# A change to a kernel

A Trainium2 kernel in raw Bass. Each change is traced through the code before it is run; then its result is given, and at the end why.

## The inputs

From the reference program:

~~~python
kernel_name = 'mk_flamingo_gated_d1_seqx_r4_4389c5'
~~~

The reference program's inputs, by name, type and shape:

~~~text
x: float32 [8, 256, 256]
ctx_1024: float32 [8, 256, 256]
mask_BxS2_bf1: bool [8, 256]
mask_BxSxS2_bf1: bool [8, 256, 256]
g_xattn: float32 [1]
g_ffn: float32 [1]
L0_xattn_Wq: float32 [256, 256]
L0_xattn_Wk: float32 [256, 256]
L0_xattn_Wv: float32 [256, 256]
L0_xattn_Wo: float32 [256, 256]
L0_xattn_bo: float32 [256]
L0_ffn_clip_x: float32 [1]
L0_ffn_clip_down: float32 [1]
L0_ffn_w_gate: float32 [704, 256]
L0_ffn_w_up: float32 [704, 256]
L0_ffn_w_down: float32 [256, 704]
~~~

## The kernel

This version passes the check below. Parts that the changes do not touch are left out, as marked.

~~~python
from contextlib import ExitStack
import concourse.bass as bass
from concourse import mybir
P = 128
ALU = mybir.AluOpType
ACT = mybir.ActivationFunctionType
AX = mybir.AxisListType
F32 = mybir.dt.float32
BF16 = mybir.dt.bfloat16
U8 = mybir.dt.uint8
I8 = mybir.dt.int8
MAGIC = 12582912.0
QMAX = 127.0
MASKED = 1e30
EPS = 1e-5
class Chain:
    def __init__(self, engine, sem):
        self.engine, self.sem, self.base, self.n = engine, sem, 0, 0
# ... lines 19 to 24 left out
    def step(self, instruction):
        self.then(instruction)
        self.wait()
    def loop(self, i, per_iteration):
        self.before = self.base + self.n
# ... lines 30 to 34 left out
def flamingo_block(nc, x, ctx_in, mask_rows, mask_full, g_xattn, g_ffn, Wq, Wk, Wv, Wo, bo,
                   clip_x, clip_down, w_gate, w_up, w_down, out):
    B, S, E = x.shape
    I = w_gate.shape[0]
    H = 16
    D = E // H
    EC = E // P
    QC = S // P
    NT = B * QC
    T = B * S
    IC = -(-I // P)
# ... lines 46 to 49 left out
    KR = 6 * D
    KM = KR + 2
    HH = H // 2
    NB = S // 32
    NCH = 4
    CW = T // NCH
    CT = CW // P
# ... lines 57 to 71 left out
    SCALE = float(D) ** -0.5
    assert E == 2 * P and S == 2 * P and D == 16 and CW == 512
# ... lines 74 to 77 left out
    with ExitStack() as stack:
        def sb(name, shape, dt=F32):
            return stack.enter_context(nc.sbuf_tensor(name, shape, dt))
        def pb(name, shape, dt=F32):
            return stack.enter_context(nc.psum_tensor(name, shape, dt))
        def sem(name):
            return stack.enter_context(nc.semaphore(name))
        x_rows = sb("x_rows", [P, NT, E])
        w_t = sb("w_t", [P, 4, EC, E])
        v_all = sb("v_all", [P, NT, E])
# ... lines 88 to 97 left out
        ident_f = sb("ident_f", [P, P])
        ident_b = sb("ident_b", [P, P], BF16)
        ones_f = sb("ones_f", [P, P])
        tg_bo = sb("tg_bo", [P, E])
        wd_scale = sb("wd_scale", [P, E])
# ... lines 103 to 106 left out
        rec = sb("rec", [P, 2, NB])
        stats1 = sb("stats1", [P, 2, QC, 6])
        mv1 = sb("mv1", [P, 2, QC, 2])
# ... lines 110 to 120 stand in the diff
        mask_all = sb("mask_all", [P, 1])
        full_rows = sb("full_rows", [P, 1], mybir.dt.int32)
        pad_u8 = sb("pad_u8", [NT, P], U8)
# ... lines 124 to 129 left out
        w_scale = sb("w_scale", [P, 2 * IC + EC])
        w_inv = sb("w_inv", [P, 2 * IC + EC])
        w_scale_x = sb("w_scale_x", [P, 2 * IC])
# ... lines 133 to 136 left out
        k_st = big[:, words:2 * words].bitcast(BF16).rearrange("p (a h s) -> p a h s", a=2, h=H)
# ... lines 138 to 153 left out
        turned = part(2 * S, True).rearrange("p (g j r) -> p g j r", g=2, j=NB)
        att = part(S).rearrange("p (j g d) -> p j g d", j=NB, g=2)
        att_t = part(2 * EC * S).rearrange("p (a c s) -> p a c s", a=2, c=EC)
# ... lines 157 to 162 stand in the diff
        up_scaled = part(CW)
        h_int = wgu_rows[:].rearrange("p g c e -> p (g c e)").bitcast(I8).rearrange(
            "p (b c t) -> p b c t", b=B, c=IC)
# ... lines 166 to 168 left out
        bank_a = pb("bank_a", [P, 3, 512])
        bank_b = pb("bank_b", [P, 4, 512])
        bank_o = pb("bank_o", [P, 512])
        bank_m = bank_a[:, 2]
        spare = (bank_o, bank_m)
# ... lines 174 to 181 left out
        idents, consts, ones_rows = sem("idents"), sem("consts"), sem("ones_rows")
# ... lines 183 to 187 left out
        stats_done, rstd_done, xn_ready = sem("stats_done"), sem("rstd_done"), sem("xn_ready")
# ... lines 189 to 196 left out
        diag_ready, diag_done, wd_scale_ready = sem("diag_ready"), sem("diag_done"), sem("wd_scale_ready")
# ... lines 198 to 201 left out
        pv_done, turn_done = sem("pv_done"), sem("turn_done")
# ... lines 203 to 205 left out
        out_scaled_done = sem("out_scaled_done")
        means_done, hat_done = sem("means_done"), sem("hat_done")
        row_done = sem("row_done")
# ... lines 209 to 214 stand in the diff
        pad_zero, h_scale_ready = sem("pad_zero"), sem("h_scale_ready")
        h_int_ready, hq_ready = sem("h_int_ready"), sem("hq_ready")
        down_done, y_scaled, x2_stored = sem("down_done"), sem("y_scaled"), sem("x2_stored")
        out_last, summed, row_sum, stored_act = sem("out_last"), sem("summed"), sem("row_sum"), sem("stored_act")
        dve_chain, pool_chain = sem("dve_chain"), sem("pool_chain")
        G, CLIP, TG, EXPC, SIG = (scal[:, n:n + 2] for n in (0, 2, 4, 6, 8))
        AMAX, S_X, INV_X, HMAX, S_H, INV_H, OUT_S, PSUM_, PALL, TMP, TMP2 = (scal[:, n:n + 1] for n in range(10, 21))
        block = stack.enter_context(nc.Block())
        def tiles(b):
            return slice(QC * b, QC * b + QC) if isinstance(b, int) else bass.ds(b * QC, QC)
        def tile(t):
            return slice(t, t + 1) if isinstance(t, int) else bass.ds(t, 1)
# ... lines 227 to 230 left out
        def ring_bank(b, what):
            return bank_a[:, ring_of(b).index(what) % 3]
        def ring_free(b, what, known):
            ring = ring_of(b)
            i = ring.index(what)
            while True:
# ... lines 237 to 249 left out
                if before and before[0] == "out" and known >= (1, 2, 1)[before[1]]:
                    return out_scaled_done, QC * b + (-1, -2, 0)[before[1]]
# ... lines 252 to 270 left out
        def alone(engine):
            engine.sem_inc(carrier, 1)
# ... lines 273 to 277 left out
        def _(sp):
# ... lines 279 to 311 left out
            def max_rows(b, p, half):
                sp.wait_ge(mp_done, 2 * b + half + 1)
                for k in range(2):
                    sp.dma_start(q_st[KR + k:KR + k + 1, p, HH * half:HH * half + HH],
                                 max_parts[:, half, k]).then_inc(max_in[half], 16)
            for b in range(B):
# ... lines 318 to 330 left out
                if 2 <= b <= 5:
                    first, half = divmod(b - 2, 2)
                    sp.wait_ge(parts_out[first], 32)
                    stack_load(first, first, 2 * half)
                    stack_load(first, first, 2 * half + 1)
            def step(b, p, i=None, ahead=True, after=True):
                max_rows(b, p, 1)
                if isinstance(b, int) and b < 2:
                    sp.wait_ge(parts_out[p], 16 + 16 * B // 2)
                for quarter in range(4):
                    if quarter == 2 and ahead:
                        max_rows(b + 1, 1 - p, 0)
                    if after:
                        sp.wait_ge(s_done, H * b + 4 * quarter + 4)
                        stack_load(b + 2, p, quarter)
# ... lines 346 to 350 left out
            sp.wait_ge(scale_ready, 1)
# ... lines 352 to 363 left out
        def _(pool):
            chain = Chain(pool, pool_chain)
            pool.memset(ident_f[:], 0.0).then_inc(idents, 1)
            pool.memset(ident_b[:], 0.0).then_inc(idents, 1)
            pool.wait_ge(idents, 2)
# ... lines 369 to 392 stand in the diff
            def lo_parts(b, p):
                for w in range(2):
                    pool.wait_ge(mid_done, 2 * b + w + 1)
                    pool.tensor_tensor(parts[:, p, w, LO[w]], resid[:, p, w], parts[:, p, w, MID[w]],
                                       ALU.subtract).then_inc(lo_done, 1)
# ... lines 398 to 404 stand in the diff
                chain.loop(i, 10)
                project(i * 2, 0)
# ... lines 407 to 410 left out
            for f in range(EC):
                for k in range(EC):
                    cols = slice(k * P, (k + 1) * P)
                    done = pool.tensor_copy(w_rows[:, 0, f, cols].rearrange("p (n g d) -> p n g d", n=4, g=2),
                                            w_rows[:, 3, f, cols].rearrange("p (g n d) -> p n g d", g=2, n=4))
            done.then_inc(wo_ordered, 1)
            def v_copy(b, p):
                alone(pool)
                pool.tensor_copy(v_cur[:, p, :, :, 0:D],
                                 v_all[:, tiles(b)].rearrange("p c (h d) -> p c h d", h=H)).then_inc(v_ready, 1)
            def max_split(b, half):
                pool.wait_ge(mf_done, 2 * b + half + 1)
                alone(pool)
                chain.step(pool.tensor_copy(max_parts[:, half, 0], max_f[:, half]))
                pool.tensor_tensor(max_parts[:, half, 1], max_f[:, half], max_parts[:, half, 0],
                                   ALU.subtract).then_inc(mp_done, 1)
            def second_rstd(b, p):
                pool.wait_ge(means_done, b + 1)
                alone(pool)
                rstd(newton[:, 2], mv2_now[:, p, :, 1], newton[:, 0], newton[:, 1], rs2[:, tiles(b)]).then_inc(rs2_ready, 1)
            def hat(b, p):
                pool.wait_ge(v_ready, b + 1)
                chain.step(pool.tensor_scalar(minus_mean[:, p], mv2_now[:, p, :, 0], -1.0, 0.0, ALU.mult, ALU.add))
                pool.wait_ge(rs2_ready, b + 2)
                for c in range(QC):
                    t = tile(b * QC + c)
                    done = pool.tensor_scalar(v_all[:, t].squeeze(1), x_rows[:, t].squeeze(1), minus_mean[:, p, c:c + 1],
                                              rs2[:, t], ALU.add, ALU.mult)
                done.then_inc(hat_done, 1)
            def residual(b, c):
                pool.wait_ge(x_res_ready, b + 1)
                pool.wait_ge(out_scaled_done, QC * b + c + 1)
                t = tile(b * QC + c)
                pool.tensor_tensor(x_rows[:, t].squeeze(1), x_rows[:, t].squeeze(1), out_scaled[:, c], ALU.add
                                   ).then_inc(x2_done, 1)
            def scale_heads(b, pair):
# ... lines 447 to 449 left out
                pool.tensor_tensor(att[:].rearrange("p j g d -> p g j d"), turned[:, :, :, 0:D],
                                   rec[:].unsqueeze(3).to_broadcast([P, 2, NB, D]), ALU.mult).then_inc(scaled_done, 1)
            def add_bias(b):
                pool.tensor_tensor(x_rows[:, tiles(b)], x_rows[:, tiles(b)],
                                   tg_bo[:].unsqueeze(1).to_broadcast([P, QC, E]), ALU.add
                                   ).then_inc(x_res_ready, 1)
            def step(b, p):
                if b:
                    pool.wait_ge(max_in[1], 32 * b)
                max_split(b, 1)
                if b >= 3:
                    hat(b - 3, 1 - p)
                if b:
                    scale_heads(b - 1, 1)
                    pool.wait_ge(pv_done, GROUPS * b)
                v_copy(b + 1, 1 - p)
                if b >= 2:
                    residual(b - 2, 1)
                add_bias(b)
                pool.wait_ge(max_in[0], 32 * (b + 1))
                max_split(b + 1, 0)
                if b:
                    residual(b - 1, 0)
                scale_heads(b, 0)
                if 2 <= b < B - 2:
                    second_rstd(b - 2, p)
# ... lines 476 to 484 left out
            pool.wait_ge(v_stored, B + 1)
            for b in range(B - 1):
# ... lines 487 to 505 stand in the diff
            pool.wait_ge(pad_zero, 2)
            def over_scale(n):
                pool.tensor_scalar(x_int[:, n].rearrange("p t e -> p (t e)"), hats(n), INV_X, 0.0, ALU.mult, ALU.add
# ... lines 509 to 515 stand in the diff
                for m, c in enumerate(POOL_CHUNKS):
                    pool.wait_ge(silu_done, n * IC + c + 4)
                    pool.wait_ge(up_copied, 2 * n + m + 2)
                    pool.tensor_tensor(h_all[:, c, n * CW:(n + 1) * CW], up_scaled[:], silu[:, 1], ALU.mult
                                       ).then_inc(pool_h_done, 1)
            pool.wait_ge(x2_stored, 16 * ONTO)
            for b in range(ONTO):
                pool.wait_ge(y_scaled, b + 5)
                pool.dma_start(out_dram[:, tiles(b)], v_all[:, tiles(b)], accum_op=ALU.add).then_inc(summed, 16)
            for b in range(ONTO, B - 1):
                pool.wait_ge(y_scaled, b + 5)
                pool.tensor_tensor(x_rows[:, tiles(b)], x_rows[:, tiles(b)], v_all[:, tiles(b)], ALU.add
                                   ).then_inc(row_sum, 1)
        @block.scalar
        def _(act):
# ... lines 531 to 535 left out
            def weight_copy(n):
                act.wait_ge(w_tr, n + 1)
                src = spare[n % 2][:].rearrange("p (c f) -> p c f", c=EC)
                if n < 2:
                    for c in range(EC):
                        done = act.activation(w_t[:, n, c].rearrange("p (d h) -> p d h", d=D),
                                              src[:, c].rearrange("p (h d) -> p d h", d=D), ACT.Copy)
                else:
                    done = act.activation(w_t[:, n], src, ACT.Copy)
                done.then_inc(w_ready, 1)
            def xt_copy(b, p):
                act.wait_ge(xt_done, b + 1)
                act.activation(xn_t[:, p], bank_b[:, p], ACT.Copy).then_inc(xn_t_ready, 1)
            def project(b, p, j, ahead=True, pieces=(0, 0, 0), middle=None, first=None):
                for w, done in enumerate((q_done, k_done)):
# ... lines 551 to 553 left out
                    act.activation(parts[:, p, w, HI[w]], bank_a[:, w], ACT.Copy).then_inc(hi_done, 1)
# ... lines 555 to 560 left out
                for w in range(2):
                    act.wait_ge(res_done, 2 * b + w + 3)
                    act.activation(parts[:, p, w, MID[w]], resid[:, p, w], ACT.Copy).then_inc(mid_done, 1)
# ... lines 564 to 577 left out
            def max_copy(b, half, start=False):
                act.wait_ge(mt_done, 2 * b + half + 1)
                if not start:
                    act.wait_ge(mp_done, 2 * b + half - 1)
                src = bank_m if start and not half else ring_bank(b - 1 + half, "max_tr" if half else "next_max_tr")
                act.activation(max_f[:, half], src[0:HH, 0:S], ACT.Copy).then_inc(mf_done, 1)
# ... lines 584 to 586 left out
            def round_weights(first, last):
                if last > first:
                    act.wait_ge(w_scaled, 1)
                for rows, whole, n, r in weight_pieces[first:last]:
                    act.activation(whole, rows, ACT.Copy, scale=w_inv[0:r, n:n + 1]).then_inc(w_rounded, 1)
            def widen_weights(whole, to, rounded):
                act.wait_ge(w_rounded, rounded)
                act.activation(to, whole, ACT.Copy).then_inc(w_whole, 1)
# ... lines 595 to 619 left out
            act.activation(EXPC, CLIP, ACT.Exp, scale=-1.0).then_inc(tanhs, 1)
# ... lines 621 to 626 left out
            def exp(b, h):
# ... lines 628 to 630 left out
                act.activation(probabilities(h), ring_bank(b, ("exp", h)).rearrange("p (c s) -> p c s", c=QC), ACT.Exp,
                               scale=SCALE).then_inc(exp_done, 1)
            def scaled_out(b, c, bank):
# ... lines 634 to 637 left out
                act.activation(out_scaled[:, c], bank[:, 0:E], ACT.Copy, scale=gate_x[:, t:t + 1]
                               ).then_inc(out_scaled_done, 1)
            def ffn_weights(n):
                act.wait_ge(wq_tr, n + 1)
                bank = bank_b[:, n % 2].bitcast(BF16)
                if n < 9:
                    c = 2 * (n - 6)
                    w = 2 if n < 8 else 1
                    act.activation(wd_t[:, c:c + w], bank[:, 0:w * E].rearrange("p (c e) -> p c e", c=w),
                                   ACT.Copy).then_inc(wq_ready, 1)
                else:
                    act.activation(wd_t[0:ILAST, IC - 1], bank[0:ILAST, 0:E], ACT.Copy).then_inc(wq_ready, 1)
# ... lines 650 to 656 left out
            def step(b, p, ahead=True):
                if b == 0:
                    act.wait_ge(parts_out[0], 16 + 16 * B // 2)
                for h in range(H):
                    exp(b, h)
                    for what, of, _ in at_head(ACT_AT if ahead else ACT_LAST, h, b, p, b, ahead):
                        other(what, b, of, b == 0)
                    weights_beside(b, h)
            for b in range(7):
                step(b, b % 2)
            step(7, 1, ahead=False)
# ... lines 668 to 673 stand in the diff
            for c in range(QC):
                t = (B - 1) * QC + c
# ... lines 676 to 688 stand in the diff
            def silus(n, copy=True):
                for c in range(IC):
                    u = n * IC + c
# ... lines 692 to 694 left out
                    act.activation(silu[0:r, c % 3], bank_b[0:r, c % 3], ACT.Silu,
                                   scale=w_scale_x[0:r, c:c + 1]).then_inc(silu_done, 1)
                    if c in POOL_CHUNKS:
                        act.wait_ge(up_done, u + 1)
                        act.activation(up_scaled[:], bank_a[:, 0], ACT.Copy, scale=w_scale_x[:, IC + c:IC + c + 1]
# ... lines 700 to 708 stand in the diff
            act.wait_ge(h_scale_ready, 1)
            act.activation(h_int[:, 0, :, P:S], h_all[:, :, P:S], ACT.Copy, scale=INV_H).then_inc(h_int_ready, 1)
            for b in range(1, B):
                act.activation(h_int[:, b], h_all[:, :, b * S:(b + 1) * S], ACT.Copy, scale=INV_H
# ... lines 713 to 717 left out
        def _(dve):
# ... lines 719 to 725 left out
            def stats(b, p, j):
                dve.wait_ge(x_in[p], j * 16 + 16)
                alone(dve)
                for c in range(QC):
                    chain.then(dve.bn_stats(stats1[:, p, c], x_rows[:, tile(b * QC + c)]))
                chain.wait()
                alone(dve)
# ... lines 733 to 738 stand in the diff
                    done = dve.tensor_scalar(xn[:, p, c], x_rows[:, tile(b * QC + c)].squeeze(1),
                                             mv1[:, p, c, 0:1], rs1[:, p, c:c + 1], ALU.subtract, ALU.mult)
                done.then_inc(xn_ready, 1)
# ... lines 742 to 744 left out
            def maxima(b, p, h, bank):
                dve.wait_ge(a_done, H * b + h + 1)
                dve.tensor_reduce(neg_max[:, p, :, h], bank.rearrange("p (c s) -> p c s", c=QC),
                                  axis=AX.X, op=ALU.max, negate=True).then_inc(max_done, 1)
            def residue(b, p, w):
                dve.wait_ge(hi_done, 2 * b + w + 1)
                dve.tensor_tensor(resid[:, p, w], bank_a[:, w], parts[:, p, w, HI[w]], ALU.subtract
# ... lines 752 to 761 left out
            def mask_sums(n):
                dve.wait_ge(mask_in, 16)
                t = bass.ds(n * (NT // 4), NT // 4)
                chain.then(dve.tensor_reduce(mask_sum[:, t], mask_u8[:, t], axis=AX.X, op=ALU.add))
            def weight_amax(g):
                dve.wait_ge(ffn_w_in, 80)
                chain.then(dve.tensor_reduce(w_amax[:, bass.ds(g * IC, IC - 1)], wgu_rows[:, tile(g), 0:IC - 1].squeeze(1),
                                             axis=AX.X, op=ALU.max, apply_absolute_value=True))
                chain.then(dve.tensor_reduce(w_amax[0:ILAST, bass.ds(g * IC + (IC - 1), 1)],
                                             wgu_rows[0:ILAST, tile(g), IC - 1].squeeze(1),
                                             axis=AX.X, op=ALU.max, apply_absolute_value=True))
# ... lines 773 to 778 stand in the diff
            normalise(1, 1)
            stats(2, 0, 1)
# ... lines 781 to 795 left out
            dve.tensor_reduce(mask_all[:], mask_sum[:], axis=AX.X, op=ALU.min).then_inc(all_ready, 1)
# ... lines 797 to 801 left out
            dve.tensor_scalar(tg_bo[:], tg_bo[:], TG[:, 0:1], None, ALU.mult).then_inc(tg_ready, 1)
            chain.step(dve.tensor_scalar(EXPC, EXPC, 1.0, None, ALU.add))
            chain.then(dve.reciprocal(SIG, EXPC))
            chain.step(dve.reciprocal(poison[:], poison[:]))
            chain.step(dve.tensor_scalar(poison[:], poison[:], 0.0, None, ALU.mult))
            dve.tensor_reduce(PSUM_, poison[:], axis=AX.X, op=ALU.add).then_inc(poison_sum, 1)
            dve.tensor_scalar(gate_x[:], poison[:], TG[:, 0:1], None, ALU.add).then_inc(gate_ready, 1)
            chain.step(dve.tensor_reduce(w_amax[:, 2 * IC:], wd_rows[:], axis=AX.X, op=ALU.max, apply_absolute_value=True))
            chain.step(dve.tensor_scalar(w_scale[:], w_amax[:], 1.0 / QMAX, None, ALU.mult))
            dve.reciprocal(w_inv[:], w_scale[:]).then_inc(w_scaled, 1)
# ... lines 812 to 823 left out
            def turn(b, pair, g=slice(0, 2)):
# ... lines 825 to 828 left out
                done.then_inc(turn_done, 1)
            def reciprocals(b, pair, g=slice(0, 2), turns=1, own=False):
                dve.wait_ge(turn_done, 2 * b + pair + turns)
# ... lines 832 to 848 left out
            def residual(b):
                dve.wait_ge(x_res_ready, b + 1)
                for c in range(QC):
                    t = b * QC + c
                    dve.wait_ge(wo_done, QC * b + c + 1)
                    dve.scalar_tensor_tensor(x_rows[:, t], bank_b[:, 2 + c, 0:E], gate_x[:, t:t + 1],
                                             x_rows[:, t], ALU.mult, ALU.add).then_inc(x2_done, 1)
# ... lines 856 to 859 left out
            def row_means(b, p):
                chain.wait()
                if not (isinstance(b, int) and b == 0):
                    dve.wait_ge(hat_done, b)
# ... lines 864 to 866 left out
                done.then_inc(means_done, 1)
            def row_maxima(b):
                dve.wait_ge(hat_done, b + 2)
                dve.tensor_reduce(row_max[:, tiles(b)], v_all[:, tiles(b)], axis=AX.X, op=ALU.max,
                                  apply_absolute_value=True).then_inc(row_done, 1)
            def last_row_maxima():
                dve.wait_ge(means_done, B)
# ... lines 874 to 878 left out
                dve.tensor_reduce(row_max[:, tiles(B - 1)], v_all[:, tiles(B - 1)], axis=AX.X, op=ALU.max, apply_absolute_value=True
                                  ).then_inc(row_done, 1)
# ... lines 881 to 905 left out
            def step(b, p, known=B):
                for h in range(H):
                    for what, of, q in at_head(DVE_AT, h, b, p, known):
                        other(what, of, q)
                    maxima(b + 1, 1 - p, h, bank_b[:, h % 4])
            def groups(b, pair, g=slice(0, 2), turns=1):
# ... lines 912 to 918 left out
            def last_step():
# ... lines 920 to 934 left out
                groups(B - 1, 1, slice(0, 1))
                row_maxima(B - 3)
                groups(B - 1, 1, slice(1, 2), 2)
# ... lines 938 to 940 left out
                statistics(B - 1)
            for b in range(B - 1):
# ... lines 943 to 957 stand in the diff
            dve.reciprocal(INV_X, S_X).then_inc(scale_ready, 1)
            dve.wait_ge(scale_ready, 1)
            def whole_x(n, t=slice(0, CT)):
                dve.tensor_copy(xq_b[:, n, t], x_int[:, n, t]).then_inc(xq_ready, 1)
            def quantise_ahead():
# ... lines 963 to 973 stand in the diff
            up_banks = (bank_b[:, 3], bank_a[:, 0], bank_a[:, 1])
            def h_maximum(n, c):
# ... lines 976 to 980 left out
                chain.then(dve.tensor_reduce(h_max[0:r, tile(u)], h_all[0:r, c, bass.ds(n * CW, CW)], axis=AX.X, op=ALU.max,
                                             apply_absolute_value=True))
            def products(n, first=False):
                for c, maxima_of in zip(DVE_CHUNKS, ((), (0,), (2, 1), (3,))):
# ... lines 985 to 987 left out
                    dve.scalar_tensor_tensor(h_all[0:r, c, bass.ds(n * CW, CW)], up_banks[c % 3][0:r],
                                             w_scale_x[0:r, IC + c:IC + c + 1], silu[0:r, c % 3],
                                             ALU.mult, ALU.mult).then_inc(h_done, 1)
# ... lines 991 to 1000 left out
            dve.tensor_reduce(TMP2, h_max[:], axis=AX.X, op=ALU.max).then_inc(amax_part, 1)
            dve.wait_ge(amax_spread, 2)
            chain.step(dve.tensor_reduce(HMAX, bank_m[:, 0:P], axis=AX.X, op=ALU.max))
            chain.step(dve.tensor_scalar(S_H, HMAX, SIG[:, 1:2], 1.0 / QMAX, ALU.mult, ALU.mult))
# ... lines 1005 to 1007 left out
            chain.step(dve.tensor_scalar(h_int[:, 0, :, 0:P], h_all[:, :, 0:P], INV_H, None, ALU.mult))
            dve.tensor_copy(hq[:, :, 0:P], h_int[:, 0, :, 0:P]).then_inc(hq_ready, 1)
            def whole(b):
                dve.wait_ge(h_int_ready, b + 1)
                t = slice(b * S + (P if b == 0 else 0), (b + 1) * S)
# ... lines 1013 to 1028 left out
            for c in range(QC):
# ... lines 1030 to 1032 left out
                dve.tensor_tensor(x_rows[:, t], x_rows[:, t], v_all[:, t], ALU.add).then_inc(out_last, 1)
        @block.tensor
        def _(pe):
            mm, tr = nc.tensor.matmul, nc.tensor.transpose
# ... lines 1037 to 1061 left out
            def max_tr(b, p, half, to, used):
                if used:
                    pe.wait_ge(*used)
                pe.wait_ge(max_done, H * b + HH * (half + 1))
# ... lines 1066 to 1068 left out
            def early_scores(h, masked):
# ... lines 1070 to 1078 left out
                for c in range(QC):
                    to = bank_b[:, h % 4, c * S:(c + 1) * S]
# ... lines 1081 to 1084 left out
            def project(b, p, j, ahead=True, between=None, first=None):
                for w, (src, ready, done) in enumerate(((xn_t, xn_t_ready, q_done), (ctx_t, ctx_t_ready, k_done))):
                    pe.wait_ge(ready, b + 1)
                    pe.wait_ge(res_done, 2 * b + w + 1)
                    for f in range(EC):
                        for k in range(EC):
                            last = mm(bank_a[:, w, f * S:(f + 1) * S], w_t[:, w, k, f * P:(f + 1) * P],
                                      src[:, p, k * S:(k + 1) * S], start=(k == 0), stop=(k == EC - 1))
                        if f == EC - 1:
                            last.then_inc(done, 1)
# ... lines 1095 to 1099 left out
                for c in range(QC):
                    for k in range(EC):
                        last = mm(bank_o[:, c * E:(c + 1) * E], ctx_t[:, p, k * S + c * P:k * S + (c + 1) * P],
                                  w_t[:, 2, k], start=(k == 0), stop=(k == EC - 1))
                    if c == QC - 1:
                        last.then_inc(v_done, 1)
# ... lines 1106 to 1138 left out
            def ffn_weights(n):
# ... lines 1140 to 1142 left out
                bank = bank_b[:, n % 2].bitcast(BF16)
# ... lines 1144 to 1163 left out
            def attend(masked):
                def scores_for_max(b, p, j, h):
# ... lines 1166 to 1168 left out
                    for c in range(QC):
                        to = bank_b[:, h % 4, c * S:(c + 1) * S]
# ... lines 1171 to 1175 left out
                def scores_for_exp(b, p, h, known):
# ... lines 1177 to 1181 left out
                    for k in range(QC):
                        to = ring_bank(b, ("exp", h))[:, k * S:(k + 1) * S]
# ... lines 1184 to 1190 left out
                def product_with_v(b, p, g, start=False):
# ... lines 1192 to 1194 left out
                    if g % 2 == 0 and not start:
                        pe.wait_ge(turn_done, 2 * b + g // 2)
# ... lines 1197 to 1220 left out
                def step(b, p, j, known=2 * B, ahead=True, after=True):
                    for h in range(H):
                        scores_for_exp(b, p, h, known)
                        if h + AHEAD < H:
                            if ahead:
                                scores_for_max(b + 1, 1 - p, j + p, h + AHEAD)
                        elif after:
                            scores_for_max(b + 2, p, j + 1, h + AHEAD - H)
                        for what, of, q in at_head(PE_AT if ahead else PE_LAST, h, b, p, known, ahead):
                            other(what, b, p, of, q, known)
                            if not ahead and what == "max_tr":
                                ffn_weights(0)
                                ffn_weights(1)
                        if not ahead and h == H - 2:
                            product_with_v(b, p, 2)
                        if not ahead and h in (6, 9, 11, 12):
                            ffn_weights({6: 2, 9: 3, 11: 4, 12: 5}[h])
                project_and_scores(6, 0, 3, 0, masked)
                project_and_scores(7, 1, 3, HH, masked)
                pe.wait_ge(ones_rows, 1)
# ... lines 1241 to 1253 left out
                pe.wait_ge(turn_done, 2 * B)
                product_with_v(7, 1, 3)
# ... lines 1256 to 1303 stand in the diff
                            alone(pe)
                            for k in range(EC):
                                cols = slice(half * 2 * P, (half + 1) * 2 * P)
                                last = mm(to[:, cols], wgu_t[:, g, k, 0:P], xq_t[:, k, cols],
                                          start=(k == 0), stop=(k == EC - 1))
# ... lines 1309 to 1315 stand in the diff
                                (bank_b[0:r, c % 3], (silu_done, u + 1), gate_done),
                                (up_banks[c % 3][0:r], up_free(n, c), up_done))):
                            pe.wait_ge(*free)
                            alone(pe)
                            for k in range(EC):
                                last = mm(to, wgu_t[:, g, k, c * P:c * P + r], xq_t[:, k, bass.ds(n * CW, CW)],
                                          start=(k == 0), stop=(k == EC - 1))
                            last.then_inc(done, 1)
# ... lines 1324 to 1330 left out
                pe.wait_ge(amax_part, 2)
                spread(bank_m[:, 0:P], TMP2).then_inc(amax_spread, 1)
                def down_tile(b, c, to):
                    pe.wait_ge(hq_ready, b + 2 if b else c + 1)
                    for f in range(IC):
                        last = mm(to, hq[:, f, bass.ds(b * S + c * P, P)], wd_t[:, f],
                                  start=(f == 0), stop=(f == IC - 1))
                    return last
                def down(b, bank):
                    pe.wait_ge(y_scaled, b + 1)
                    for c in range(QC):
                        last = down_tile(b, c, bank_b[:, bank, c * E:(c + 1) * E])
                    last.then_inc(down_done, 1)
# ... lines 1344 to 1348 left out
                down_tile(B - 1, 1, bank_a[:, 0, 0:E]).then_inc(down_done, 1)
# ... lines 1350 to 1377 left out
~~~

## The check

Each version is built for the chip and then run in the instruction-level simulator with its race detector on. The run must end, and the outputs must be finite and agree with the reference within bounds. A version can fail by a data race, a semaphore race, a deadlock, NaN or inf, wrong values, a read of memory that it has not written, or a refusal by the build. The simulator fills memory that was never written with NaN and refuses most reads of bytes that still belong to an earlier tile. The race detector takes semaphore waits and drains, with what follows from them, as order. Queue order serves between TensorE's matmuls and transposes, except in the row-tile case below; on another engine it does not order a compute instruction's write after an earlier compute instruction's read, whatever the distance. It also counts as data races, when nothing orders them, two engines on one PSUM bank and 32-partition quadrant, reads included; two matmuls from different row tiles of one tiling mode into one bank and quadrant; and two Pool instructions in which different Q7 cores both read or both write the same 16 partitions, the cores being counted from each operand's start partition. A wait on an engine's compute instruction covers its earlier compute instructions. Most reads of SBUF or PSUM bytes last written under another tensor's name are refused, padding included.

## Change 1, to the kernel above

~~~diff
--- before.py
+++ after.py
@@ -110,11 +110,12 @@
         rs1 = sb("rs1", [P, 2, QC])
         newton = sb("newton", [P, 3, QC])
         minus_mean = sb("minus_mean", [P, 2, QC])
-        minus_half = sb("minus_half", [P, 2, QC])
-        newton_two = sb("newton_two", [P, 3, 2, QC])
+        minus_half = sb("minus_half", [P, QC])
         stats2 = sb("stats2", [P, QC, 6])
         mv2_now = sb("mv2_now", [P, 2, QC, 2])
         rs2 = sb("rs2", [P, NT])
+        rough = sb("rough", [P, 4, QC])
+        hat_t = sb("hat_t", [P, EC, CW])
         row_max = sb("row_max", [P, NT])
         scal = sb("scal", [P, 24])
         mask_sum = sb("mask_sum", [P, NT])
@@ -157,6 +158,7 @@
         out_scaled = part(QC * E).rearrange("p (c e) -> p c e", c=QC)
         p_second = part(HH * QC * S).rearrange("p (h c s) -> p h c s", h=HH, c=QC)
         x_int = part(NCH * CT * E // 4, True).bitcast(I8).rearrange("p (a t e) -> p a t e", a=NCH, t=CT)
+        first_int = x_int[:, 0].rearrange("p t e -> p (t e)").rearrange("p (k t) -> p k t", k=EC)
         xq_b = part(NCH * CT * E // 2).bitcast(BF16).rearrange("p (a t e) -> p a t e", a=NCH, t=CT)
         xq_t = part(EC * T // 2).bitcast(BF16).rearrange("p (c t) -> p c t", c=EC)
         silu = part(3 * CW).rearrange("p (a t) -> p a t", a=3)
@@ -209,6 +211,7 @@
         rs2_ready, amax_part, amax_spread, scale_ready = (
             sem("rs2_ready"), sem("amax_part"), sem("amax_spread"), sem("scale_ready"))
         poison_sum, x_over_scale, last_hat = sem("poison_sum"), sem("x_over_scale"), sem("last_hat")
+        rough_done, hat_tr, hat_t_ready, xq_first = sem("rough_done"), sem("hat_tr"), sem("hat_t_ready"), sem("xq_first")
         xq_ready, xq_tr, xq_t_ready = sem("xq_ready"), sem("xq_tr"), sem("xq_t_ready")
         pool_h_done, up_copied, pool_x = sem("pool_h_done"), sem("up_copied"), sem("pool_x")
         gate_done, up_done, silu_done, h_done = sem("gate_done"), sem("up_done"), sem("silu_done"), sem("h_done")
@@ -369,24 +372,25 @@
             for m in (ident_f, ident_b):
                 pool.affine_select(out=m[:], in_=m[:], compare_op=ALU.not_equal, fill=1.0, base=0,
                                    pattern=[[-1, P]], channel_multiplier=1).then_inc(idents, 1)
-            chain.step(pool.memset(minus_half[:].rearrange("p a c -> p (a c)"), -0.5))
+            chain.step(pool.memset(minus_half[:], -0.5))
             pool.sem_inc(rs2_ready, 1)
             pool.sem_inc(hat_done, 1)
             pool.memset(wd_t[ILAST:P, IC - 1], 0.0).then_inc(pad_zero, 1)
             pool.wait_ge(pad_zero, 1)
-            pool.memset(k_st[KR:KM].rearrange("r a h s -> r (a h s)").bitcast(mybir.dt.uint32), 0x3F803F80
-                        ).then_inc(ones_rows, 1)
-            pool.wait_ge(ones_rows, 1)
-            def rstd(y, var, v, t, out, half=minus_half[:, 0]):
+            def rstd(y, var, v, t, out):
                 alone(pool)
                 chain.step(pool.tensor_scalar(v, var, EPS, None, ALU.add))
-                chain.step(pool.tensor_tensor(y, v, half, ALU.pow))
+                chain.step(pool.tensor_tensor(y, v, minus_half[:], ALU.pow))
                 chain.step(pool.tensor_tensor(t, v, y, ALU.mult))
                 chain.step(pool.tensor_tensor(v, t, y, ALU.mult))
                 alone(pool)
                 chain.step(pool.tensor_scalar(t, v, -0.5, 1.5, ALU.mult, ALU.add))
                 alone(pool)
                 return pool.tensor_tensor(out, y, t, ALU.mult)
+            def rough_root(var):
+                alone(pool)
+                chain.step(pool.tensor_scalar(rough[:, 0], var, EPS, None, ALU.add))
+                pool.tensor_tensor(rough[:, 1], rough[:, 0], minus_half[:], ALU.pow).then_inc(rough_done, 1)
             def project_rstd(b, p, i=None):
                 pool.wait_ge(stats_done, b + 1)
                 rstd(rs1[:, p], mv1[:, p, :, 1], newton[:, 0], newton[:, 1], rs1[:, p]).then_inc(rstd_done, 1)
@@ -398,7 +402,13 @@
             def project(b, p, i=None):
                 project_rstd(b + 3, 1 - p)
                 lo_parts(b, p)
-            for b in range(3):
+            pool.wait_ge(stats_done, 1)
+            rough_root(mv1[:, 0, :, 1])
+            pool.wait_ge(rough_done, 1)
+            pool.memset(k_st[KR:KM].rearrange("r a h s -> r (a h s)").bitcast(mybir.dt.uint32), 0x3F803F80
+                        ).then_inc(ones_rows, 1)
+            pool.wait_ge(ones_rows, 1)
+            for b in range(1, 3):
                 project_rstd(b, b % 2)
             pool.wait_ge(rstd_done, 3)
             with pool.Fori(0, 2) as i:
@@ -487,19 +497,18 @@
                 step(b, b % 2)
             pool.wait_ge(max_in[1], 32 * (B - 1))
             max_split(B - 1, 1)
+            add_bias(B - 1)
             residual(B - 3, 1)
-            add_bias(B - 1)
+            second_rstd(B - 4, 0)
             residual(B - 2, 0)
             residual(B - 2, 1)
-            pool.wait_ge(means_done, B - 2)
-            alone(pool)
-            rstd(newton_two[:, 2], mv2_now[:, :, :, 1], newton_two[:, 0], newton_two[:, 1],
-                 rs2[:, QC * (B - 4):QC * (B - 2)].rearrange("p (a c) -> p a c", a=2), minus_half[:]).then_inc(rs2_ready, 2)
             hat(B - 4, 0)
+            second_rstd(B - 3, 1)
             hat(B - 3, 1)
             second_rstd(B - 2, 0)
             hat(B - 2, 0)
-            second_rstd(B - 1, 1)
+            pool.wait_ge(means_done, B)
+            rough_root(mv2_now[:, 1, :, 1])
             pool.wait_ge(rs2_ready, B + 1)
             pool.wait_ge(pv_done, GROUPS * B)
             pool.memset(h_all[ILAST:P, IC - 1], 0.0).then_inc(pad_zero, 1)
@@ -509,7 +518,6 @@
                                    ).then_inc(pool_x, 1)
             pool.wait_ge(scale_ready, 1)
             pool.wait_ge(last_hat, 1)
-            pool.wait_ge(xq_ready, 2)
             over_scale(2)
             over_scale(3)
             for n in range(NCH):
@@ -668,6 +676,11 @@
             act.wait_ge(gate_ready, 1)
             for n in range(6, 10):
                 ffn_weights(n)
+            act.wait_ge(diag_done, 1)
+            act.activation(wd_scale[:], bank_o[:, 0:E], ACT.Copy).then_inc(wd_scale_ready, 1)
+            for f in range(EC):
+                act.wait_ge(hat_tr, f + 1)
+                act.activation(hat_t[:, f], bank_a[:, f], ACT.Copy).then_inc(hat_t_ready, 1)
             act.activation(scal[:, 21:22], magic[:], ACT.Silu)
             act.wait_ge(rs2_ready, B + 1)
             act.wait_ge(row_done, B)
@@ -676,13 +689,8 @@
                 done = act.activation(v_all[:, t], v_all[:, t], ACT.Copy, scale=rs2[:, t:t + 1])
             done.then_inc(last_hat, 1)
             act.wait_ge(scale_ready, 1)
-            def first_xq_copy(half):
-                act.wait_ge(xq_tr, half + 1)
-                cols = slice(half * 2 * P, (half + 1) * 2 * P)
-                act.activation(xq_t[:, :, cols], spare[half][:].bitcast(BF16).rearrange("p (k t) -> p k t", k=EC)[:, :, cols],
-                               ACT.Copy).then_inc(xq_t_ready, 1)
             def xq_copy(n):
-                act.wait_ge(xq_tr, n + 2)
+                act.wait_ge(xq_tr, n)
                 act.activation(xq_t[:, :, bass.ds(n * CW, CW)],
                                bank_m[:].bitcast(BF16).rearrange("p (k t) -> p k t", k=EC), ACT.Copy
                                ).then_inc(xq_t_ready, 1)
@@ -700,9 +708,10 @@
                                        ).then_inc(up_copied, 1)
                     if c == 3 and copy:
                         xq_copy(n + 1)
-            act.activation(x_int[:, 0, 2:4], v_all[:, 2:4], ACT.Copy, scale=INV_X).then_inc(x_over_scale, 1)
-            first_xq_copy(0)
-            first_xq_copy(1)
+            act.wait_ge(hat_t_ready, EC)
+            act.activation(first_int[:, :, 2 * P:], hat_t[:, :, 2 * P:], ACT.Copy, scale=INV_X).then_inc(x_over_scale, 1)
+            act.wait_ge(x_over_scale, 1)
+            act.activation(xq_t[:, :, 2 * P:CW], first_int[:, :, 2 * P:], ACT.Copy).then_inc(xq_t_ready, 1)
             with act.Fori(0, NCH - 1) as n:
                 silus(n)
             silus(3, copy=False)
@@ -733,6 +742,11 @@
                 for c in range(QC):
                     done = dve.bn_aggr(mv1[:, p, c], stats1[:, p, c])
                 done.then_inc(stats_done, 1)
+            def root(n, out, done):
+                dve.wait_ge(rough_done, n)
+                chain.step(dve.scalar_tensor_tensor(rough[:, 2], rough[:, 1], -0.5, rough[:, 0], ALU.mult, ALU.mult))
+                chain.step(dve.scalar_tensor_tensor(rough[:, 3], rough[:, 2], 1.0, rough[:, 1], ALU.mult, ALU.mult))
+                dve.scalar_tensor_tensor(out, rough[:, 3], 1.5, rough[:, 1], ALU.add, ALU.mult).then_inc(done, 1)
             def normalise(b, p):
                 dve.wait_ge(rstd_done, b + 1)
                 for c in range(QC):
@@ -773,6 +787,7 @@
             chain.step(dve.memset(w_amax[:], 1.0))
             chain.then(dve.memset(h_max[:], 0.0))
             stats(0, 0, 0)
+            root(1, rs1[:, 0], rstd_done)
             normalise(0, 0)
             stats(1, 1, 0)
             ctx_copy(0, 0)
@@ -943,15 +958,15 @@
                 step(b, b % 2, b)
             last_step()
             last_row_maxima()
-            dve.wait_ge(diag_done, 1)
+            last = slice((B - 1) * QC, B * QC)
+            root(2, rs2[:, last], rs2_ready)
+            dve.wait_ge(rs2_ready, B + 1)
+            dve.wait_ge(row_done, B)
+            chain.step(dve.tensor_tensor(row_max[:, last], row_max[:, last], rs2[:, last], ALU.mult))
+            dve.tensor_reduce(TMP, row_max[:], axis=AX.X, op=ALU.max).then_inc(amax_part, 1)
+            dve.wait_ge(wd_scale_ready, 1)
             chain.step(dve.tensor_reduce(PALL, bank_o[:, E:E + P], axis=AX.X, op=ALU.add))
             chain.then(dve.tensor_tensor(SIG[:, 0:1], SIG[:, 0:1], PALL, ALU.add))
-            dve.tensor_copy(wd_scale[:], bank_o[:, 0:E]).then_inc(wd_scale_ready, 1)
-            dve.wait_ge(rs2_ready, B + 1)
-            dve.wait_ge(row_done, B)
-            last = slice((B - 1) * QC, B * QC)
-            chain.step(dve.tensor_tensor(row_max[:, last], row_max[:, last], rs2[:, last], ALU.mult))
-            dve.tensor_reduce(TMP, row_max[:], axis=AX.X, op=ALU.max).then_inc(amax_part, 1)
             dve.wait_ge(amax_spread, 1)
             chain.step(dve.tensor_reduce(AMAX, bank_m[:, 0:P], axis=AX.X, op=ALU.max))
             chain.step(dve.tensor_scalar(S_X, AMAX, SIG[:, 0:1], 1.0 / QMAX, ALU.mult, ALU.mult))
@@ -963,11 +978,10 @@
                 for n in (2, 3):
                     dve.wait_ge(pool_x, n - 1)
                     whole_x(n)
-            chain.step(dve.tensor_scalar(x_int[:, 0, 0:2], v_all[:, 0:2], INV_X, None, ALU.mult))
-            whole_x(0, slice(0, 2))
+            dve.wait_ge(hat_t_ready, EC)
+            chain.step(dve.tensor_scalar(first_int[:, :, 0:2 * P], hat_t[:, :, 0:2 * P], INV_X, None, ALU.mult))
+            dve.tensor_copy(xq_t[:, :, 0:2 * P], first_int[:, :, 0:2 * P]).then_inc(xq_first, 1)
             chain.step(dve.tensor_scalar(w_scale_x[:], w_scale[:, 0:2 * IC], S_X, None, ALU.mult))
-            dve.wait_ge(x_over_scale, 1)
-            whole_x(0, slice(2, 4))
             chain.step(dve.tensor_scalar(x_int[:, 1].rearrange("p t e -> p (t e)"), hats(1), INV_X, None, ALU.mult))
             whole_x(1)
             dve.wait_ge(pad_zero, 2)
@@ -1256,48 +1270,48 @@
                 ffn_weights(8)
                 for f in range(EC):
                     pe.wait_ge(at_done, 2 * B - 1 + f)
+                    if f:
+                        pe.wait_ge(hat_done, 3)
+                        pe.wait_ge(out_scaled_done, QC * (B - 1))
                     for c in range(QC):
                         done = mm(bank_b[:, 2 + c, 0:E], att_t[:, 1, f, c * P:(c + 1) * P], w_t[:, 3, f],
                                   start=(f == 0), stop=(f == EC - 1))
                         if f == EC - 1:
                             done.then_inc(wo_done, 1)
+                    if f == 0:
+                        weight_scales()
                 ffn_weights(9)
                 feed_forward()
-            def feed_forward():
-                def spread(to, column):
-                    return tr(to, column.to_broadcast([P, P]), ident_f[:])
+            def spread(to, column):
+                return tr(to, column.to_broadcast([P, P]), ident_f[:])
+            def weight_scales():
+                pe.wait_ge(turn_done, 2 * B + 1)
                 pe.wait_ge(diag_ready, 1)
                 pe.wait_ge(poison_sum, 1)
                 mm(bank_o[:, 0:E], ones_f[:], wd_diag[:].rearrange("p c e -> p (c e)"), start=True, stop=True)
                 spread(bank_o[:, E:E + P], PSUM_).then_inc(diag_done, 1)
+            def feed_forward():
+                for f in range(EC):
+                    for t in range(CT):
+                        done = tr(bank_a[:, f, t * P:(t + 1) * P], v_all[:, t, f * P:(f + 1) * P], ident_f[:])
+                    done.then_inc(hat_tr, 1)
                 pe.wait_ge(wq_ready_dve, 6)
                 pe.wait_ge(wq_ready, 4)
                 pe.wait_ge(x2_done, QC * B)
                 pe.wait_ge(amax_part, 1)
                 spread(bank_m[:, 0:P], TMP).then_inc(amax_spread, 1)
-                pe.wait_ge(wd_scale_ready, 1)
                 def xq_transpose(n):
-                    pe.wait_ge(xq_ready, n + 2)
+                    pe.wait_ge(xq_ready, n)
                     bank = bank_m[:].bitcast(BF16)
                     for k in range(EC):
                         for t in range(CT):
                             done = tr(bank[:, k * CW + t * P:k * CW + (t + 1) * P], xq_b[:, n, t, k * P:(k + 1) * P],
                                       ident_b[:])
                     done.then_inc(xq_tr, 1)
-                def first_xq_transpose(half):
-                    pe.wait_ge(xq_ready, half + 1)
-                    bank = spare[half][:].bitcast(BF16)
-                    for k in range(EC):
-                        for t in range(2 * half, 2 * half + 2):
-                            done = tr(bank[:, k * CW + t * P:k * CW + (t + 1) * P], xq_b[:, 0, t, k * P:(k + 1) * P],
-                                      ident_b[:])
-                    done.then_inc(xq_tr, 1)
-                first_xq_transpose(0)
-                first_xq_transpose(1)
                 up_banks = (bank_b[:, 3], bank_a[:, 0], bank_a[:, 1])
                 def first_product():
                     for half in range(2):
-                        pe.wait_ge(xq_t_ready, half + 1)
+                        pe.wait_ge(*((xq_first, 1), (xq_t_ready, 1))[half])
                         for g, (to, free, done) in enumerate(((bank_b[:, 0], (silu_done, 1), gate_done),
                                                               (up_banks[0], product_free(0, 0), up_done))):
                             pe.wait_ge(*free)
@@ -1309,7 +1323,7 @@
                             if half == 1:
                                 last.then_inc(done, 1)
                 def gate_up(n, first=0, ahead=True):
-                    pe.wait_ge(xq_t_ready, n + 2)
+                    pe.wait_ge(xq_t_ready, n + 1)
                     for c in range(first, IC):
                         r, u = (P if c < IC - 1 else ILAST), n * IC + c
                         for g, (to, free, done) in enumerate((
~~~

### Trace

1. The hunks, in order.
 - Buffers: `minus_half` becomes [P, QC]; `newton_two` goes; `rough` [P,4,QC] and `hat_t` [P,EC,CW] are new.
 - `first_int` is a view of `x_int[:, 0]`.
 - Four semaphores: `rough_done`, `hat_tr`, `hat_t_ready`, `xq_first`.
 - Pool start: the `k_st[KR:KM]` memset moves later; `rough_root` is added; `project_rstd` runs for b=1,2 only.
 - Pool tail: `add_bias` moves earlier, rstd runs one block at a time, the last block uses `rough_root`; the wait on `xq_ready` 2 goes.
 - ACT: copies `wd_scale` from `bank_o`, copies `bank_a[:, 0..1]` to `hat_t`, and writes the second half of chunk 0 straight to `xq_t`; `xq_copy` waits n.
 - DVE: `root` called twice, the `wd_scale` copy removed, the first half of chunk 0 written to `xq_t`.
 - PE: `weight_scales` between the two wo passes, v_all transposes into `bank_a`, xq counts lowered.

2. Does `root` compute the same value? rough2 = y·(−0.5)·v, rough3 = rough2·1·y, out = (rough3+1.5)·y. That is the Newton step of `rstd`. Each dependent DVE instruction follows a `chain.step`, which supplies the wait that the Trainium skill's VectorE page asks for on a same-engine read after write. All operands are [P,2] in SBUF from partition 0. Closed.

3. Can `rstd_done` be met by the wrong increment at the start? DVE runs stats(0), root(1) (+1), normalise(0) (waits 1), stats(1). Pool's `project_rstd(1)` waits `stats_done` 2, which comes from an instruction after root(1), so its increment follows. Pool then makes 2 and 3, and `pool.wait_ge(rstd_done, 3)` holds. No cycle: root(1) needs `rough_done` 1, which needs only `stats_done` 1. `mv1[:, 0]` is rewritten by stats(2), after normalise(1) waited for 2, hence after Pool's read.

4. Does the moved memset collide with other Q7 cores? It starts at partition 96, so its cores are counted differently from the pow before it. `pool.wait_ge(rough_done, 1)` precedes it and `pool.wait_ge(ones_rows, 1)` follows. PE still waits `ones_rows` 1. The `chain.loop(i, 10)` count is 2 × 5 steps, unchanged.

5. Pool tail counts, with B=8 (implied by steps 0..6 and `step(7, 1, ahead=False)`). `rs2_ready` starts at 1; steps 2..5 bring it to 5. second_rstd(4) gives 6 and hat(4) waits 6; second_rstd(5) gives 7 and hat(5) waits 7; second_rstd(6) gives 8 and hat(6) waits 8. DVE gives 9 = B+1, only after `rough_done` 2, which follows all Pool increments. Pool, ACT and DVE wait 9. Closed.

6. Is `mv2_now` overwritten too early? row_means(6) waits `hat_done` 6, which is hat(4); row_means(7) waits 7, which is hat(5). second_rstd(4) and (5) precede those hats on Pool, and each hat waits its `rs2_ready`. `rough_root(mv2_now[:, 1, :, 1])` follows `means_done` 8 and the parity of block 7 is 1. Good.

7. `rough` reuse: Pool's second write to slots 0 and 1 follows `rstd_done` 3, which includes root(1)'s last read. root(2) writes slots 2 and 3 after DVE itself waited for `rstd_done`. The later `h_all` memset starts at ILAST, but `rs2_ready` 9 covers every earlier Pool instruction through `rough_done`.

8. `add_bias(7)` earlier: it touches x_rows of block 7, while residual(5,1) touches block 5. `x_res_ready` has Pool alone as producer. The normalise reads of block 7 precede the maxima that `max_split(7, 1)` waited for. Closed.

9. `weight_scales` in `bank_o` before the last wo pass. Could DVE still read V products there? `turn_done` 17 is the last turn: the final pair is split, `groups(B - 1, 1, slice(1, 2), 2)`. Can that turn wait on PE's second wo pass? Before it stands row_maxima(5), needing hat(5), which needs residual(6,1) with `out_scaled_done` 14, from wo of block 6. None needs the new point. The producer of `diag_ready` is left out, so its order against `wo_done` of block 7 cannot be read; nothing printed ties them.
 The matmul uses columns 0:256 and the transpose 256:384, each a finished group, so clearing written-bits loses no sum.

10. The `bank_o` readers: ACT copies after `diag_done`, DVE reads `PALL` after `wd_scale_ready` 1. The PSUM page counts two readers of one bank as a collision; that wait separates them. ACT reaches its copy after ffn_weights(9), which PE issues without waiting on it. PE's removed `wd_scale_ready` wait went with the `bank_o` transposes; later PE work follows `xq_first`, which follows `PALL`.

11. Transposes into `bank_a[:, 0..1]`: 4 × 128 fp32 = 512 columns, one bank per f. Sources are v_all tiles 0..3, blocks 0 and 1; hat(1) makes `hat_done` 1+2 = 3, the value waited for. Old readers of the banks: exp reads are behind V products and `at_done` 16; block 6 out reads are behind `out_scaled_done` 14. fp32 goes to fp32 through `ident_f`. PE's next write to `bank_a[:, 0]` is up product c=1, after `xq_first`, which DVE signals after `hat_t_ready` 2. Closed.

12. Layout: hat_t[p, f, t·128+r] is feature f·128+p of token t·128+r. `first_int` is 1024 bytes as (2, 512), and `xq_t[:, k, token]` matches. DVE writes tokens 0:256 and ACT 256:512, disjoint. DVE's copy follows a `chain.step`; ACT waits `x_over_scale` 1. `INV_X` is covered by `scale_ready`.

13. Does DVE writing `xq_t` hit a live alias? It follows `amax_spread` 1, and PE waited for `x2_done` 16 before that, so wo reads and Pool residuals are over.

14. Counts: whole_x(1..3) give `xq_ready` 1..3; xq_transpose(n) waits n; xq_copy(n) waits `xq_tr` n and leaves `xq_t_ready` n+1; gate_up(n) waits n+1. gate_up(0) also needs the first half, and first_product waited for `xq_first`.

15. Removed Pool wait on `xq_ready` 2: over_scale(2) and over_scale(3) write x_int slots 2 and 3, disjoint from `first_int`. Old users of those bytes are behind `scale_ready` 1, and hats(3) is behind `last_hat`. DVE reads slots 2 and 3 after `pool_x`. It guarded no shared bytes.

16. `wd_scale` is now written by ACT. DVE waits for it directly; any other reader stands in left-out lines. `hat_t` adds 4 KiB per partition and the total cannot be formed.

17. Ranking: no fault found in printed lines. The riskiest new access is the transpose into `bank_a`, closed by the waits on `out_scaled_done` and `at_done` 16, with reuse closed by `xq_first`. What remains open is the SBUF total and the hidden `diag_ready` producer. The forecast is a pass.

Verdict before the run: it passes the check (chance of passing: 78 in 100).

### Result

The version failed with a data race.

~~~text
RaceCondition: Single-core race (core 0)
READ(w_scale_x) without proper synchronization with prior op WRITE(w_scale_x) which is DVE instruction #350, but this READ is only synchronized with DVE instructions through #349.
Prior Instruction I-2441 : DVE TensorScalarPtr out=[dt.float32@w_scale_x_set:[[12, 128], [1, 12]]] in=[dt.float32@w_scale_set:[[14, 128], [1, 12]], dt.float32@scal_set+11:[[24, 128], [1, 1]]] op0=AluOpType.mult reverse0=False op1=AluOpType.bypass reverse1=False apply_transpose=False is_tensor_scalar_addr=False is_scalar_tensor_tensor=False is_tensor_tensor_scan=False negate_second_output=False  update:S[dve_chain]++1
Current Instruction I-1618 : ACT Activation wait:S[h_done]>=R[Activation_tmp_1615] out=[dt.float32@arena_set+5120:[[8192, 128], [1, 512]]] in=[dt.float32@bank_b_set:[[2048, 128], [1, 512]], 0, dt.float32@w_scale_x_set:[[12, 128], [1, 1]], 0] func=ActivationFunctionType.Silu  update:S[silu_done]++1
~~~

## Trying a fix

The message's prior line is DVE instruction #350, the `tensor_scalar` that writes `w_scale_x` from `w_scale` and `S_X`; its current line is the ACT Silu reading column 0 as `scale`, ordered only through #349. In the patched order the instruction just before the write is the copy that raises `xq_first`. PE's `first_product` waits for `xq_first`, then raises `gate_done`, on which the Silu likely waits in the left-out lines. Before the change, `whole_x(0, slice(2, 4))` followed the write and its `xq_ready` increment carried the order. The lines that replaced it set off the race. The write must precede a signal that ACT observes. Placing it before the `xq_first` copy covers the Silu and, through `up_done`, the `up_scaled` reads at once, without another semaphore.

~~~diff
--- before.py
+++ after.py
@@ -981,6 +981,6 @@
             dve.wait_ge(hat_t_ready, EC)
             chain.step(dve.tensor_scalar(first_int[:, :, 0:2 * P], hat_t[:, :, 0:2 * P], INV_X, None, ALU.mult))
+            chain.step(dve.tensor_scalar(w_scale_x[:], w_scale[:, 0:2 * IC], S_X, None, ALU.mult))
             dve.tensor_copy(xq_t[:, :, 0:2 * P], first_int[:, :, 0:2 * P]).then_inc(xq_first, 1)
-            chain.step(dve.tensor_scalar(w_scale_x[:], w_scale[:, 0:2 * IC], S_X, None, ALU.mult))
             chain.step(dve.tensor_scalar(x_int[:, 1].rearrange("p t e -> p (t e)"), hats(1), INV_X, None, ALU.mult))
             whole_x(1)
~~~

The write of `w_scale_x` is now complete before the copy that raises `xq_first`, so PE's products and everything behind `gate_done` and `up_done` follow it. No count, operand or space total changes, and the moved step needs only `S_X` and `w_scale`, both already ordered, so no cycle arises. The build passed its space limits in the failed run. A second race hidden later in the feed-forward part is the remaining risk. Chance of passing: 88 in 100.

The patched version passed the check.

The run confirms that the write of `w_scale_x` needed to precede a signal leading to ACT, and no second fault showed; the patched version was not run on a chip. The patch cures the race with no new semaphore. It gives up one overlap: PE's first product, which does not read `w_scale_x`, now also waits for that write. The Silu's wait on `gate_done` stays a guess at left-out lines, marked as likely.

## Why change 1 failed

The deciding rule comes from the check: a semaphore wait orders what its increment follows, so `xq_first` published nothing that DVE issued after it. `xq_t_ready` 1 comes from ACT itself and rests on no later DVE instruction, and `chain.step` makes only DVE wait. In the passing kernel `xq_ready` 2 led on through the second transpose, the ACT copy and the product to the Silu. The Trainium skill's architecture page agrees: engines run in parallel, and unsynchronized access to the same memory is a real hazard. A chip could therefore scale with stale bytes. Whether timing would hide it is not run.

The trace in hindsight. No step visited `w_scale_x`. Step 1 recorded that the first half of chunk 0 goes to `xq_t`, but not that the unchanged context line `chain.step(dve.tensor_scalar(w_scale_x[:], ...))` now stands after the last DVE increment that the first product needs. Step 14 closed the hand-off on counts alone: "gate_up(0) also needs the first half, and first_product waited for `xq_first`". The counts are right, but they show only that `xq_t` is ready.

The removed `dve.wait_ge(x_over_scale, 1)` and `whole_x(0, slice(2, 4))` stood directly after that write, and `first_xq_transpose` waited for `xq_ready` up to 2. Asking what else that second increment published gives `w_scale_x`, and the printed `silus` reads it. Step 17 named the `bank_a` transposes as the riskiest access. The patched version keeps them unchanged and passes, so they were not the fault.

To carry over. When a change removes or replaces an increment that led to another engine, list every write issued before the old increment and after the new one, and check that each reader on another engine still has a wait that covers it.
